# A change to a kernel

A Trainium2 kernel in raw Bass. Each change is traced through the code before it is run; then its result is given, and at the end why.

## The inputs

From the reference program:

~~~python
kernel_name = 'mk_prb_d1_jaxref_r4_9ba0bd'
~~~

The reference program's inputs, by name, type and shape:

~~~text
L0_attn_hidden_states: float32 [1, 2048, 512]
L0_attn_Wq: float32 [512, 384]
L0_attn_Wk: float32 [512, 384]
L0_attn_Wv: float32 [512, 768]
L0_attn_Wa: float32 [512, 6]
L0_attn_Wb: float32 [512, 6]
L0_attn_Wg: float32 [512, 768]
L0_attn_Wo: float32 [768, 512]
L0_attn_conv_wq: float32 [384, 4]
L0_attn_conv_wk: float32 [384, 4]
L0_attn_conv_wv: float32 [768, 4]
L0_attn_A_log: float32 [6]
L0_attn_dt_bias: float32 [6]
L0_attn_norm_weight: float32 [128]
L0_ffn_gate_cp: float32 [8134]
L0_ffn_up_cp: float32 [8134]
L0_ffn_down_cp: float32 [8134]
~~~

## The kernel

This version passes the check below. Parts that the changes do not touch are left out, as marked.

~~~python
import concourse.bass as bass
from concourse import mybir
from contextlib import ExitStack
import numpy as np
F32 = mybir.dt.float32
F16 = mybir.dt.float16
BF16 = mybir.dt.bfloat16
U8 = mybir.dt.uint8
ALU = mybir.AluOpType
ACT = mybir.ActivationFunctionType
T_ALL, D = 2048, 512
HB = D // 128
ST = 512
NST = T_ALL // ST
CH = 128
NCH = ST // CH
NH, DK, DV = 6, 64, 128
NPAIR = NH // 2
KD, VD = NH * DK, NH * DV
TAPS = 4
NQK = 2 * KD // 128
NV = VD // 128
NBLK = NQK + NV
WCOLS = 2 * KD + 2 * VD
EPS = 1e-5
INTER = 2048
IB = INTER // 128
SUB = 32
NSUB = CH // SUB
W_SCALE = 64.0
NCP = max(16, int(INTER * D / 128.9))
NCOL = INTER * D // 128
NCR = NCOL // 128
MID = 64
NW = 8
# ... lines 36 to 42 stand in the diff
KQ_HEADS = ((0, 2), (1, 3), (4,), (5,))
def spline_shapes():
    n = NCOL * 128
    t = np.linspace(0.0, NCP - 1.0, n, dtype=np.float64)
    i = np.clip(np.floor(t).astype(np.int64), 0, NCP - 2)
    first = i.reshape(NCOL, 128)[:, 0]
    knot = (i.reshape(NCOL, 128) == first[:, None]).sum(axis=1)
    step = (NCP - 1.0) / (n - 1)
    start = t.reshape(NCOL, 128)[:, 0] - first
    frac = (start + MID * step).astype(np.float32).reshape(128, NCR)
    powers = np.stack([((np.arange(128) - MID) * step) ** k for k in range(4)])
    hi = powers.astype(np.float16)
    lo = (powers - hi).astype(np.float16)
    shift = np.arange(NCOL) - first
    cuts = [0] + [int(c) for c in np.nonzero(np.diff(shift))[0] + 1] + [NCOL]
    runs = [(a, b, int(first[a])) for a, b in zip(cuts[:-1], cuts[1:])]
# ... lines 59 to 62 left out
def group_shapes(knot, start, powers, step):
# ... lines 64 to 84 left out
    hi = basis.astype(np.float16)
    own = kn[member].transpose(1, 0, 2).reshape(128, NG, 1)
    before = (own > sample.reshape(1, NG, NW)).reshape(128, NG * NW)
# ... lines 88 to 91 left out
class At:
    def __init__(self, reg, off):
        self.reg, self.off = reg, off
    def val(self, per, n):
        assert self.first() or self.off * per + n > 0
        return self.off * per + n if self.reg is None else self.reg * per + (self.off * per + n)
    def idx(self):
        return self.off if self.reg is None else self.reg + self.off
    def first(self):
        return self.reg is None and self.off == 0
class Steps:
    def __init__(self, per):
        self.per, self.n = per, 0
# ... lines 105 to 110 left out
def bank_uses():
# ... lines 112 to 141 left out
            order += [(6, ("QS", c, 0)), (7, ("QS", c, 1)), (4, ("dS", c)), (5, ("AU", c, 0)), (6, ("AU", c, 1))]
    per, table = [0] * 8, {}
    for bank, u in order:
# ... lines 145 to 172 stand in the diff
        self.pieces = [(A.Wk, 0, 0), (A.Wq, 0, KD)]
        self.pieces += [(A.Wg, 384 * i, 2 * KD + VD + 384 * i) for i in range(2)]
        self.pieces += [(A.Wv, 384 * i, 2 * KD + 384 * i) for i in range(2)]
    def parts(self, i):
        P = self.P
        if i < len(self.pieces):
            col = self.pieces[i][2]
            return (self.stage[i % NSTG].rearrange("p (b n) -> p b n", b=HB),
# ... lines 181 to 187 left out
    def load_piece(self, eng, i):
        if i >= NSTG:
            eng.wait_ge(self.lo_done, self.count(i - NSTG))
        if i < len(self.pieces):
            w, c0, _ = self.pieces[i]
# ... lines 193 to 197 left out
    def load_decay_weights(self, sp):
        sp.dma_start(self.ab_stage[:, :, 0:NH], self.A.Wa.rearrange("(b p) n -> p b n", p=128)).then_inc(self.ab_in, 16)
        sp.dma_start(self.ab_stage[:, :, NH:2 * NH], self.A.Wb.rearrange("(b p) n -> p b n", p=128)).then_inc(self.ab_in, 16)
    def load_small(self, sp):
        A, P, small_in = self.A, self.P, self.small_in
        sp.dma_start(P.dtb[:], A.dt_bias.partition_broadcast(128)).then_inc(small_in, 16)
        sp.dma_start(P.nega[:], A.A_log.partition_broadcast(128)).then_inc(small_in, 16)
# ... lines 205 to 207 left out
        sp.dma_start(P.taps[:, NQK:NBLK, :], A.cwv.rearrange("(b p) t -> p b t", p=128)).then_inc(small_in, 16)
        sp.dma_start(self.nw[:], A.nw.rearrange("(p a) -> p a", a=1)).then_inc(small_in, 16)
        sp.dma_start(self.frac[:, 0, :], A.frac).then_inc(small_in, 16)
    SMALL = 16 * (2 + 2 * NPAIR + 3)
    def pad_control_points(self, sp):
        A, scr, padded = self.A, self.scr, self.padded
        for m, cp in enumerate((A.gate_cp, A.up_cp, A.down_cp)):
            row = cp.rearrange("(a n) -> a n", a=1)
            sp.dma_start(scr.pad[m:m + 1, 1:1 + NCP], row).then_inc(padded, 16)
            sp.dma_start(scr.pad[m:m + 1, 0:1], row[:, 0:1]).then_inc(padded, 16)
            for e in range(2):
                sp.dma_start(scr.pad[m:m + 1, 1 + NCP + e:2 + NCP + e], row[:, NCP - 1:NCP]).then_inc(padded, 16)
    def gather_control_points(self, sp):
        scr, runs = self.scr, self.A.runs
        sp.wait_ge(self.padded, 12 * 16)
        for c0, c1, j0 in runs:
            src = bass.AP(tensor=scr.pad.tensor, offset=scr.pad.offset + j0,
# ... lines 225 to 240 stand in the diff
    def piece_high(self, act, i):
        act.wait_ge(self.staged[i % NSTG], 16 * (i // NSTG + 1))
        src, hi, _ = self.parts(i)
        if i == len(self.pieces):
            act.wait_ge(self.small_in, self.SMALL)
            self.nc.scalar.activation(self.nw_s[:], self.nw[:], ACT.Copy, scale=W_SCALE).then_inc(self.nw_ready, 1)
            act.wait_ge(self.nw_ready, 1)
        scale = W_SCALE if i < len(self.pieces) else self.nw_s[:]
        self.nc.scalar.activation(hi, src, ACT.Copy, scale=scale).then_inc(self.hi_done, 1)
    def decay_rates(self, act):
        P = self.P
# ... lines 252 to 255 left out
    def decay_weights_low(self, dve):
        dve.wait_ge(self.hi_done, 3)
        self.nc.vector.scalar_tensor_tensor(out=self.P.wab_lo[:], in0=self.ab_stage[:], scalar=W_SCALE, in1=self.P.wab_hi[:],
                                            op0=ALU.mult, op1=ALU.subtract).then_inc(self.lo_done, 1)
    def piece_low(self, dve, i):
        dve.wait_ge(self.hi_done, self.count(i))
        src, hi, lo = self.parts(i)
        scale = W_SCALE if i < len(self.pieces) else self.nw_s[:]
# ... lines 264 to 307 stand in the diff
        def made(ins):
            n[0] += 1
# ... lines 310 to 330 left out
def attend(nc, A, scr, P, nst=NST):
    uses, per = bank_uses()
    with ExitStack() as ctx:
        def sb(name, shape, dt=F32):
            return ctx.enter_context(nc.sbuf_tensor(name, shape, dt))
        def sem(name):
            return ctx.enter_context(nc.semaphore(name))
# ... lines 338 to 341 left out
        raw = sb("raw", [128, 3, ST + TAPS - 1])
        cv = sb("cv", [128, 2, ST])
# ... lines 344 to 359 left out
        inv = sb("inv", [128, 3, SUB * SUB])
# ... lines 361 to 394 left out
        halo_used, raw_ready, cv_ready, silu_done, sq_ready = (
            sem("halo_used"), sem("raw_ready"), sem("cv_ready"), sem("silu_done"), sem("sq_ready"))
# ... lines 397 to 404 left out
        prep = Preparation(nc, A, scr, P, sb, sem,
                           [BA[:, 0, NCHH // 2 * i:NCHH // 2 * (i + 1), :].rearrange("p i c -> p (i c)") for i in range(2)]
                           + [V[:, NCH // 2 * i:NCH // 2 * (i + 1), :, :].rearrange("p c h d -> p (c h d)") for i in range(2)],
                           inv[:].rearrange("p i c -> p (i c)"), W[:].rearrange("p i c -> p (i c)"), T1)
        late_full, late_done = sem("late_full"), sem("late_done")
        ODD = (slice(SUB, 2 * SUB), slice(3 * SUB, 4 * SUB))
        EVEN = (slice(0, SUB), slice(2 * SUB, 3 * SUB))
        TOP, BOTTOM = slice(0, 64), slice(64, 128)
# ... lines 413 to 419 stand in the diff
        x_v = A.x.rearrange("(s t p) d -> s p t d", t=NCH, p=128)
        y_v = scr.y.rearrange("(s t p) d -> s t p d", t=NCH, p=128)
        xr_v = A.x.rearrange("(s t p) d -> s t p d", t=NCH, p=128)
# ... lines 423 to 433 left out
        def _(pe):
# ... lines 435 to 445 left out
            def ln_transposes(s, tiles):
                if not s.first():
                    pe.wait_ge(downs.picked, NCH * (s.idx() - 1) + (2 if tiles[0] == 0 else 3))
# ... lines 449 to 508 left out
            def chunk_scores(s, c):
                if c == 0:
                    pe.wait_ge(silu_done, s.val(NBLK, NQK))
                for p, heads in enumerate(KQ_HEADS):
                    ps, f = claim(("KQ", c, p), s)
                    for k, h in enumerate(heads):
                        rows = slice(DK * (h % 2), DK * (h % 2) + DK)
# ... lines 516 to 524 left out
            def solve(s):
                pe.wait_ge(t32_step, s.val(T32_STEPS, T32_STEPS - 1))
                for k in range(NCH + 3):
# ... lines 528 to 554 left out
                    c, c2 = k - 2, k - 3
# ... lines 556 to 579 left out
            def state_products(s, c, name, which):
                out = [claim((name, c, hf), s) for hf in range(2)]
                for h in range(NH):
                    rows = slice(DK * (h % 2), DK * (h % 2) + DK)
# ... lines 584 to 717 left out
        def _(dve):
# ... lines 719 to 750 left out
            def link(ins):
                n = steps.next()
                ins.then_inc(dve_step, 1)
                dve.wait_ge(dve_step, n)
# ... lines 755 to 827 left out
            def invert_blocks(s):
                t32.start(s)
                def step(ins):
# ... lines 831 to 846 left out
                for j in range(SUB - 1):
                    n = SUB - 1 - j
                    todo = []
                    for k in range(2):
                        c0, c1 = half * k, min(half * (k + 1), j + 1)
# ... lines 852 to 975 left out
            def recur(b, c, following=None):
# ... lines 977 to 990 left out
                downs.pick(dve, NCH * b.idx() + c, SCRATCH)
                state(b, c)
                if following is not None and c == 0:
                    ln_moments(following)
# ... lines 995 to 1000 stand in the diff
                residual(b, NCH - 2)
                og_part(b, NCH - 1)
# ... lines 1003 to 1007 left out
            prep.piece_low(dve, 0)
# ... lines 1009 to 1013 left out
            dve.wait_ge(prep.small_in, prep.SMALL)
            dve.wait_ge(prep.nega_ready, 2)
            dve.wait_ge(prep.const_made, CONSTANTS)
# ... lines 1017 to 1042 left out
        def _(act):
            sc = nc.scalar
            def xn_high(s, tiles):
                if not s.first() and tiles[0] == 0:
                    act.wait_ge(spilled, s.val(32, 0))
                for t in tiles:
                    filled(act, ("ln", t), s)
                    ps, _ = out_of(("ln", t))
# ... lines 1051 to 1058 left out
            def gates(s, c, h):
# ... lines 1060 to 1063 left out
                ps, d = out_of(u)
                sc.activation(gate[:, c, 384 * h:384 * h + 384], ps[:, 0:384], ACT.Silu, scale=1.0 / W_SCALE).then_inc(d, 1)
            def raw_out(s, n):
# ... lines 1067 to 1072 stand in the diff
                    act.wait_ge(raw_ready, s.val(NBLK, n - 2))
                    if 3 <= n < NQK + 3:
                        act.wait_ge(cv_ready, s.val(NQK, n - 2))
                    else:
                        act.wait_ge(v_conv, s.val(NV, (n - 2 if n < 3 else n - NQK - 2)))
                sc.activation(raw[:, n % 3, TAPS - 1:], ps[:], ACT.Copy, scale=1.0 / W_SCALE).then_inc(d, 1)
            def v_taps(s, n):
                i = n - NQK
                ready(act, ("blk", n), s)
                act.wait_ge(silu_done, s.val(NBLK, n - 1))
# ... lines 1083 to 1091 left out
                act.wait_ge(raw_ready, s.val(NBLK, n + 1))
# ... lines 1093 to 1116 left out
            def decay_exps(s):
# ... lines 1118 to 1121 left out
                for r in range(2):
                    rows = slice(DK * r, DK * r + DK)
# ... lines 1124 to 1132 left out
            def take_diagonals(s, c):
# ... lines 1134 to 1138 left out
                for q in range(NSUB):
                    rows = slice(SUB * q, SUB * q + SUB)
                    ins = sc.activation(diag[rows, NH * c:NH * c + NH, :], BA[rows, 0, NH * c:NH * c + NH, rows], ACT.Copy)
                ins.then_inc(diag_ready, 1)
            def place_inverses(s):
                act.wait_ge(t32_step, s.val(T32_STEPS, T32_STEPS - 1))
                for q in range(2):
                    rows = slice(SUB * q, SUB * q + SUB)
# ... lines 1147 to 1219 left out
            def og_high(s, c):
                for hf in range(2):
                    u = ("OT", c, hf)
                    filled(act, u, s)
                    ps, _ = out_of(u)
# ... lines 1225 to 1267 left out
        def _(pool):
# ... lines 1269 to 1272 left out
            def spill(s):
# ... lines 1274 to 1276 left out
                pool.dma_start(scr.xl[s.idx()], x_lo[:].rearrange("p b c -> p (b c)")).then_inc(spilled, 16)
# ... lines 1278 to 1280 left out
            def halo(s, n):
                ready(pool, ("blk", n), s)
                g_.tensor_tensor(out=raw[:, n % 3, 0:TAPS - 1], in0=P.halo[:, n, :], in1=P.zeros[:], op=ALU.add).then_inc(halo_used, 1)
                pool.wait_ge(halo_used, s.val(NBLK, n + 1))
                g_.tensor_tensor(out=P.halo[:, n, :], in0=raw[:, n % 3, ST:ST + TAPS - 1], in1=P.zeros[:], op=ALU.add).then_inc(raw_ready, 1)
            def add_taps(s, n):
# ... lines 1287 to 1289 left out
                g_.tensor_tensor(out=c, in0=c, in1=tp[:, 0, :], op=ALU.add).then_inc(tap_step, 1)
# ... lines 1291 to 1293 left out
                g_.tensor_tensor(out=tp[:, 1, :], in0=tp[:, 1, :], in1=tp[:, 2, :], op=ALU.add).then_inc(tap_step, 1)
                pool.wait_ge(tap_step, s.val(2 * NV, 2 * i + 2))
                g_.tensor_tensor(out=c, in0=c, in1=tp[:, 1, :], op=ALU.add).then_inc(v_conv, 1)
            def square(s, n):
                pool.wait_ge(silu_done, s.val(NBLK, n + 1))
                src = kq[:, n % NPAIR, n // NPAIR, :]
                g_.tensor_tensor(out=square_of(n), in0=src, in1=src, op=ALU.mult).then_inc(sq_ready, 1)
            def masked_g(s, c):
                if c >= 2:
                    filled(pool, ("D", c - 2, 1), s)
                elif not s.first():
                    pool.wait_ge(downs.picked, NCH * s.idx())
                g_.tensor_tensor(out=gm[c % 2], in0=P.upto[:].unsqueeze(1).broadcast_to([128, NH, CH]),
                                 in1=g[:, c, :].unsqueeze(2).broadcast_to([128, NH, CH]), op=ALU.mult).then_inc(gm_ready, 1)
            def mask_weights(s, c):
                ready(pool, ("KQ", c, len(KQ_HEADS) - 1), s)
                a = BA[:, 1, NH * c:NH * c + NH, :]
                g_.tensor_tensor(out=a, in0=a, in1=P.upto[:].unsqueeze(1).broadcast_to([128, NH, CH]),
                                 op=ALU.mult).then_inc(a_masked, 1)
            def local(s):
                for n in range(NQK):
                    halo(s, n)
                    if n == 4:
                        pool.wait_ge(g_ready, s.val(1, 1))
# ... lines 1318 to 1327 stand in the diff
                                 op=ALU.pow).then_inc(nk_ready, 1)
                for c in range(NCH - 1):
                    mask_weights(s, c)
                halo(s, NQK)
                for n in range(NQK, NBLK):
                    add_taps(s, n)
                    if s.first() and n == NBLK - 3:
                        pool.wait_ge(prep.coef_out, prep.COEF_OUT)
                        g_.memset(W[:], 0.0).then_inc(prep.cleared, 1)
                mask_weights(s, NCH - 1)
# ... lines 1338 to 1355 stand in the diff
            prep.constants(pool)
            g_.memset(diag[:], 0.0).then_inc(prep.diag_cleared, 1)
# ... lines 1358 to 1360 left out
            for r in range(nst - 1):
                s, b = At(None, r + 1), At(None, r)
                beside(b, 0)
                ln_scale(s)
                norm_scale(b, 0)
# ... lines 1366 to 1376 stand in the diff
                beside(b, c)
                norm_scale(b, c)
            pool.wait_ge(og_ready, b.val(NCH, NCH))
            downs.low(pool, NCH * b.idx() + NCH - 1)
        @block.sync
        def _(sp):
# ... lines 1383 to 1406 left out
            prep.store_coefficients(sp)
            downs.load_powers(sp)
            samples.load_constants(sp)
            for r in range(nst - 1):
                s, b = At(None, r + 1), At(None, r)
                load_x(s, b)
# ... lines 1413 to 1434 stand in the diff
            sp.wait_ge(v_conv, b.val(NV, NV))
            sp.wait_ge(t32_step, b.val(T32_STEPS, 3))
            for c in range(2):
                downs.load(sp, NCH * b.idx() + c)
            for c in range(2, NCH):
                downs.load(sp, NCH * b.idx() + c)
# ... lines 1441 to 1448 left out
            sp.wait_ge(samples.kept, 32)
            sp.wait_ge(downs.down_stored, 32 * nst)
# ... lines 1451 to 1455 left out
def feed(nc, A, scr, nst=NST):
    with ExitStack() as ctx:
        def sb(name, shape, dt=F32):
            return ctx.enter_context(nc.sbuf_tensor(name, shape, dt))
        def sem(name):
            return ctx.enter_context(nc.semaphore(name))
# ... lines 1462 to 1470 left out
        dw = sb("dw", [128, IB, 2, D], F16)
# ... lines 1472 to 1476 left out
        it = sb("it", [128, 2, IB, ST], F16)
        its = (it[:], dn[:].rearrange("p i a d -> p (i a d)").rearrange("p (a i c) -> p a i c", a=2, i=IB))
# ... lines 1479 to 1482 left out
        member = sb("member", [128, IB], mybir.dt.uint32)
        ident = sb("fident", [128, 128])
# ... lines 1485 to 1491 stand in the diff
        moved = [sem(f"moved{n}") for n in range(MOVES)]
        gate_made, up_made, sg_ready, h_ready, hi_ready, it_ready = (
# ... lines 1494 to 1496 left out
        y_v = scr.y.rearrange("(s t p) d -> s t p d", t=NCH, p=128)
        o_v = A.out.rearrange("(n p) d -> n p d", p=128)
# ... lines 1499 to 1507 left out
        def _(sp):
            def load_x(s):
                if not s.first():
                    sp.wait_ge(feat_made, s.val(NP, 0))
                sp.dma_start(x_hi[:].rearrange("p b c -> p (b c)"), scr.xh[s.idx()]).then_inc(x_in, 16)
                sp.dma_start(x_lo[:].rearrange("p b c -> p (b c)"), scr.xl[s.idx()]).then_inc(x_in, 16)
            def move(s, n):
                g, b = n // HB, n % HB
                sp.wait_ge(feat_lo, s.val(NP, n + 1))
                for part, half in ((f_hi, 0), (f_lo, 64)):
                    sp.dma_start(f[half + NF * b:half + NF * (b + 1), s.idx() % 2, 8 * g:8 * g + 8, :],
                                 part[:, n % MOVES, :]).then_inc(moved[n % MOVES], 16)
# ... lines 1520 to 1523 left out
            for m in range(2):
                sp.dma_start(cf[:, m].rearrange("p c f -> p (c f)"), scr.cf[m]).then_inc(features_in, 16)
# ... lines 1526 to 1542 left out
        def _(pool):
# ... lines 1544 to 1548 left out
            def gather(out, g, src, arrived):
                pool.indirect_dma_start(out, None, src, bass.IndirectOffsetOnAxis(ap=member[:, g:g + 1], axis=0)
                                        ).then_inc(arrived, 16)
            g_.memset(ident[:], 0.0).then_inc(ident_made, 1)
            pool.wait_ge(ident_made, 1)
            g_.affine_select(out=ident[:], in_=ident[:], compare_op=ALU.not_equal, fill=1.0, base=0,
# ... lines 1555 to 1561 stand in the diff
        @block.tensor
        def _(pe):
            def features(s, n):
                g, b, ps = n // HB, n % HB, pf[n % 2]
# ... lines 1566 to 1574 left out
            def turn_coefficients(n):
                m, k0 = n % 2, 4 * (n // 2)
                flat = cf[:, m].rearrange("p c f -> p (c f)")
# ... lines 1578 to 1581 left out
            def gate_up(s, i, m):
                ps, made, read = ((pg[i % 2], gate_made, sg_ready), (pu[i % 2], up_made, h_ready))[m]
                if not (s.first() and i < 2):
                    pe.wait_ge(read, s.val(IB, i - 1))
# ... lines 1586 to 1589 left out
                    for n in range(MOVES):
                        pe.wait_ge(moved[n], s.val(32 * NG8, 32 * (i // 8 + 1)))
                moving = f[:, s.idx() % 2, i, :]
# ... lines 1593 to 1600 stand in the diff
                    pe.wait_ge(it_ready, s.val(IB, 4 * j + 4))
                ps, tok, inner = pd[t % 2], slice(CH * t, CH * t + CH), its[s.idx() % 2]
                for i in range(4 * j, 4 * j + 4):
                    nc.tensor.matmul(ps[:], inner[:, 0, i, tok], dw[:, i, 0, :], start=i == 0, stop=False)
                    nc.tensor.matmul(ps[:], inner[:, 0, i, tok], dw[:, i, 1, :], start=False, stop=False)
                    ins = nc.tensor.matmul(ps[:], inner[:, 1, i, tok], dw[:, i, 0, :], start=False, stop=i == IB - 1)
                if j == 3:
                    ins.then_inc(down_made, 1)
            def groups(s, before, following):
# ... lines 1610 to 1632 left out
        def _(act):
            sc = nc.scalar
            act.dma_start(member[:], A.member).then_inc(member_in, 16)
# ... lines 1636 to 1657 left out
            def groups(s, following):
# ... lines 1659 to 1675 left out
        def _(dve):
# ... lines 1677 to 1704 left out
            def groups(s, before, following):
# ... lines 1706 to 1727 left out
class Arrays:
    def __init__(self, aps, out, runs):
        self.x = aps["x"].rearrange("a t d -> (a t) d")
        self.out = out.rearrange("a t d -> (a t) d")
        self.Wq, self.Wk, self.Wv, self.Wg, self.Wo = (aps[n] for n in ("Wq", "Wk", "Wv", "Wg", "Wo"))
        self.Wa, self.Wb, self.A_log, self.dt_bias, self.nw = (aps[n] for n in ("Wa", "Wb", "A_log", "dt_bias", "nw"))
        self.cwq, self.cwk, self.cwv = (aps[n] for n in ("cwq", "cwk", "cwv"))
        self.gate_cp, self.up_cp, self.down_cp = (aps[n] for n in ("gate_cp", "up_cp", "down_cp"))
        self.frac, self.later, self.powers = (aps[n] for n in ("frac", "later", "powers"))
        self.basis_hi, self.basis_lo, self.offsets, self.picks, self.member = (
            aps[n] for n in ("basis_hi", "basis_lo", "offsets", "picks", "member"))
        self.runs = runs
class Scratch:
    def __init__(self, dram):
        self.pad, self.ctrl = dram("pad", [3, NCP + 3]), dram("ctrl_cols", [3, 5, NCOL])
        self.rows = dram("coef_rows", [INTER, ROW])
        self.grouped, self.cf = dram("coef_grouped", [128, IB, ROW]), dram("coef_features", [2, 128, NG * NF])
        self.coef = dram("coef_down", [2, 4, 2, NCOL], F16)
        self.down = dram("down_rows", [INTER, 2 * D], F16)
        self.y = dram("y_attn", [T_ALL, D])
        self.xh, self.xl = dram("xn_hi", [NST, 128, HB * ST], F16), dram("xn_lo", [NST, 128, HB * ST], F16)
class Samples:
# ... lines 1750 to 1788 stand in the diff
                sp.wait_ge(self.grouped[n], 16 * NCH)
        sp.dma_start(self.rows, self.scr.grouped.rearrange("p g n -> p (g n)")).then_inc(self.rows_in, 16)
        sp.dma_start(self.offset, self.A.offsets.rearrange("(c e) -> c e", e=NW).partition_broadcast(128)).then_inc(self.rows_in, 16)
    def keep(self, sp, m):
        sp.wait_ge(self.selected, 2 * (m + 1))
        sp.dma_start(self.scr.cf[m], self.cf.rearrange("p c f -> p (c f)")).then_inc(self.kept, 16)
    def batch(self, pool, m, c):
        g = self.nc.gpsimd
        def link(ins):
            self.n += 1
            ins.then_inc(self.sampled, 1)
            pool.wait_ge(self.sampled, self.n)
# ... lines 1801 to 1804 left out
        first = sum(self.BATCHES[:c])
        for step in range(first, first + self.BATCHES[c]):
# ... lines 1807 to 1816 left out
    def select(self, dve, m):
        dve.wait_ge(self.sampled, self.STEPS * (m + 1))
        v = self.nc.vector
        v.copy_predicated(self.cf[:, :, 4:8], self.past, self.cubic[:, :, m, 0, :]).then_inc(self.selected, 1)
        v.copy_predicated(self.cf[:, :, 8:NF], self.before, self.early).then_inc(self.selected, 1)
class Downs:
    def __init__(self, nc, A, scr, sb, sem, eg, diag, vT, inv):
        self.nc, self.A, self.scr = nc, A, scr
        halves = eg[:].rearrange("p a h c -> p (a h c)")[0:12, DV * NCH:].bitcast(F16)
        self.coef = halves.rearrange("k (n a c) -> k n a c", n=2, a=2)
        spare = diag[:].rearrange("p c i -> p (c i)")[:, 512:768]
        self.later_in = spare.bitcast(mybir.dt.uint32).rearrange("p (n w) -> p n w", n=2)
        self.later = spare.bitcast(U8).rearrange("p (n c) -> p n c", n=2)
        self.wt = vT[:, 0:2, :]
        self.dn = inv[:, 1:3, :].rearrange("p i c -> p (i c)").bitcast(F16).rearrange("p (b a n) -> p b a n", b=IB, a=2)
        self.powers = sb("powers", [12, 128], F16)
        self.coef_in, self.powers_in = [sem(f"coef_in{n}") for n in range(2)], sem("powers_in")
        self.poly_made, self.first_copied, self.picked, self.w_hi_made, self.w_made, self.down_stored = (
            sem(n) for n in ("poly_made", "first_copied", "picked", "w_hi_made", "w_made", "down_stored"))
    def load_powers(self, sp):
        sp.dma_start(self.powers[:], self.A.powers).then_inc(self.powers_in, 16)
    def load(self, sp, n):
        if n >= 2:
            sp.wait_ge(self.picked, n - 1)
        cols = slice(512 * n, 512 * (n + 1))
        for row, part in ((0, 0), (4, 0), (8, 1)):
            sp.dma_start(self.coef[row:row + 4, n % 2], self.scr.coef[part, :, :, cols]).then_inc(self.coef_in[n % 2], 16)
        sp.dma_start(self.later_in[:, n % 2, :], self.A.later[:, 128 * n:128 * (n + 1)]).then_inc(self.coef_in[n % 2], 16)
# ... lines 1845 to 1853 left out
    def first(self, act, n, banks):
        act.wait_ge(self.poly_made, n + 1)
        if n >= 2:
            act.wait_ge(self.w_made, n - 1)
        self.nc.scalar.activation(self.wt[:, n % 2, :], banks[0][:], ACT.Copy).then_inc(self.first_copied, 1)
# ... lines 1859 to 1875 left out
    def store(self, sp, b):
        sp.wait_ge(self.w_made, NCH * (b + 1))
        rows = self.scr.down.rearrange("(b p) (a n) -> p b a n", p=128, a=2)
        for a in range(2):
            sp.dma_start(rows[:, :, a, 128 * b:128 * b + 128], self.dn[:, :, a, :]).then_inc(self.down_stored, 16)
class Persistent:
    def __init__(self, sb):
        self.w_hi, self.w_lo = sb("w_hi", [128, HB, WCOLS], F16), sb("w_lo", [128, HB, WCOLS], F16)
        self.wo_hi, self.wo_lo = sb("wo_hi", [128, NH, D], F16), sb("wo_lo", [128, NH, D], F16)
        self.wab_hi, self.wab_lo = sb("wab_hi", [128, HB, 2 * NH], F16), sb("wab_lo", [128, HB, 2 * NH], F16)
        self.taps, self.dtb, self.nega = sb("taps", [128, NBLK, TAPS]), sb("dtb", [128, NH]), sb("nega", [128, NH])
        self.ident, self.ones, self.after, self.upto = (sb(n, [128, 128]) for n in ("ident", "ones", "after", "upto"))
        self.pair = sb("pair", [128, 2])
        self.mhalf, self.phalf = sb("mhalf", [128, NCH * NH]), sb("phalf", [128, NCH * NH])
        self.S, self.halo, self.zeros = (
            sb("S", [128, NPAIR, DV]), sb("halo", [128, NBLK, TAPS - 1]), sb("zeros", [128, TAPS - 1]))
def build(nc, A, nst=NST):
    def dram(name, shape, dt=F32):
        return nc.dram_tensor(name, shape, dt, kind="Internal").ap()
    scr = Scratch(dram)
    with ExitStack() as ctx:
        def sb(name, shape, dt=F32):
            return ctx.enter_context(nc.sbuf_tensor(name, shape, dt))
        P = Persistent(sb)
# ... lines 1900 to 1905 left out
def kernel(**inputs):
# ... lines 1907 to 1910 left out
    runs, consts = spline_shapes()
    arrays.update(consts)
    aps = {n: nc.dram_tensor(f"in_{n}", a.shape, mybir.dt.from_np(a.dtype), kind="ExternalInput").ap()
# ... lines 1914 to 1918 left out
~~~

## The check

Each version is built for the chip and then run in the instruction-level simulator with its race detector on. The run must end, and the outputs must be finite and agree with the reference within bounds. A version can fail by a data race, a semaphore race, a deadlock, NaN or inf, wrong values, a read of memory that it has not written, or a refusal by the build. The simulator fills memory that was never written with NaN and refuses most reads of bytes that still belong to an earlier tile. The race detector takes semaphore waits and drains, with what follows from them, as order. Queue order serves between TensorE's matmuls and transposes, except in the row-tile case below; on another engine it does not order a compute instruction's write after an earlier compute instruction's read, whatever the distance. It also counts as data races, when nothing orders them, two engines on one PSUM bank and 32-partition quadrant, reads included; two matmuls from different row tiles of one tiling mode into one bank and quadrant; and two Pool instructions in which different Q7 cores both read or both write the same 16 partitions, the cores being counted from each operand's start partition. A wait on an engine's compute instruction covers its earlier compute instructions. Most reads of SBUF or PSUM bytes last written under another tensor's name are refused, padding included.

## Change 1, to the kernel above

~~~diff
--- before.py
+++ after.py
@@ -36,7 +36,7 @@
 NF = 8 + NW
 NP = IB // 2
 NG8 = IB // 8
-ROW = HB * 3 * 2 * 4
+ROW = HB * 2 * 2 * 4
 HALF = NH // 2 * 128
 NG = IB * HB
 NSTG = 4
@@ -145,28 +145,72 @@
         table[u] = (bank, per[bank])
         per[bank] += 1
     return table, per
+class Cubics:
+    def __init__(self, nc, step, ctrl, frac, co, t, d):
+        self.nc, self.step, self.n = nc, step, 0
+        self.p = [ctrl[:, :, k:k + 2, :] for k in range(4)]
+        self.frac, self.c, self.t, self.d = frac, co, t, d
+        self.u = frac.unsqueeze(1).broadcast_to([128, ctrl.shape[1], 2, NCR])
+    def link(self, dve, ins):
+        self.n += 1
+        ins.then_inc(self.step, 1)
+        dve.wait_ge(self.step, self.n)
+    def slopes(self, dve):
+        v, link, stt = self.nc.vector, self.link, self.nc.vector.scalar_tensor_tensor
+        p0, p1, p2, p3 = self.p
+        c1, c2, c3 = self.c
+        t1, t2 = self.t
+        link(dve, v.tensor_scalar(self.frac[:, 1, :], self.frac[:, 0, :], -1.0, None, ALU.add))
+        link(dve, v.tensor_tensor(t1, p1, p2, ALU.subtract))
+        link(dve, v.tensor_tensor(t2, p3, p0, ALU.subtract))
+        link(dve, v.tensor_scalar(t2, t2, 0.5, None, ALU.mult))
+        link(dve, stt(out=c3, in0=t1, scalar=1.5, in1=t2, op0=ALU.mult, op1=ALU.add))
+        link(dve, v.tensor_tensor(t2, p2, p0, ALU.subtract))
+        link(dve, v.tensor_scalar(c1, t2, 0.5, None, ALU.mult))
+        link(dve, stt(out=t1, in0=p1, scalar=-2.5, in1=p0, op0=ALU.mult, op1=ALU.add))
+        link(dve, stt(out=t1, in0=p2, scalar=2.0, in1=t1, op0=ALU.mult, op1=ALU.add))
+        link(dve, stt(out=c2, in0=p3, scalar=-0.5, in1=t1, op0=ALU.mult, op1=ALU.add))
+    def shifted(self, dve):
+        v, link, stt = self.nc.vector, self.link, self.nc.vector.scalar_tensor_tensor
+        c1, c2, c3 = self.c
+        t1, t2 = self.t
+        d0, d1, d2, d3 = self.d
+        link(dve, v.tensor_tensor(t1, c3, self.u, ALU.mult))
+        link(dve, stt(out=d2, in0=t1, scalar=3.0, in1=c2, op0=ALU.mult, op1=ALU.add))
+        link(dve, v.tensor_tensor(t2, d2, c2, ALU.add))
+        link(dve, v.tensor_tensor(t2, t2, self.u, ALU.mult))
+        link(dve, v.tensor_tensor(d1, t2, c1, ALU.add))
+        link(dve, v.tensor_tensor(t1, t1, c2, ALU.add))
+        link(dve, v.tensor_tensor(t1, t1, self.u, ALU.mult))
+        link(dve, v.tensor_tensor(t1, t1, c1, ALU.add))
+        link(dve, v.tensor_copy(d3, c3))
+        link(dve, v.tensor_tensor(t1, t1, self.u, ALU.mult))
+        link(dve, v.tensor_tensor(d0, t1, self.p[1], ALU.add))
 class Preparation:
     def __init__(self, nc, A, scr, P, sb, sem, stage, spline, split, T1):
         self.nc, self.A, self.scr, self.P, self.T1 = nc, A, scr, P, T1
         self.stage = stage
         self.ab_stage = sb("ab_stage", [128, HB, 2 * NH])
         self.nw, self.nw_s = sb("nw", [128, 1]), sb("nw_s", [128, 1])
-        n, k = 3 * NCR, 0
+        k = 0
         def part(width):
             nonlocal k
             k += width
             return spline[:, k - width:k]
-        self.ctrl = part(5 * n).rearrange("p (m k r) -> p m k r", m=3, k=5)
-        self.co = part(6 * n).rearrange("p (k m a r) -> p k m a r", k=3, m=3, a=2)
-        self.t1, self.t2 = (part(2 * n).rearrange("p (m a r) -> p m a r", m=3, a=2) for _ in range(2))
+        self.ctrl = part(5 * NCR).rearrange("p (m k r) -> p m k r", m=1, k=5)
+        co = part(6 * NCR).rearrange("p (k m a r) -> p k m a r", k=3, m=1, a=2)
+        t = part(4 * NCR).rearrange("p (k m a r) -> p k m a r", k=2, m=1, a=2)
         self.frac = part(2 * NCR).rearrange("p (a r) -> p a r", a=2)
-        self.rows = split[:, 0:8 * n]
-        self.dcf = self.rows.rearrange("p (r m a k) -> p k m a r", k=4, m=3, a=2)
-        self.dsp = split[:, 8 * n:8 * n + 8 * NCR].bitcast(F16).rearrange("p (h a k r) -> p h (a k) r", h=2, k=4, a=2)
+        exact = part(8 * NCR)
+        self.exact = exact.rearrange("p (a k r) -> p (a k) r", a=2, k=4)
+        d = exact.rearrange("p (m a k r) -> p k m a r", m=1, a=2, k=4)
+        self.dsp = split[:, 0:8 * NCR].bitcast(F16).rearrange("p (h a k r) -> p h (a k) r", h=2, k=4, a=2)
+        self.cubics = Cubics(nc, sem("sp_step"), self.ctrl, self.frac, [co[:, k] for k in range(3)],
+                             [t[:, k] for k in range(2)], [d[:, k] for k in range(4)])
         self.staged = [sem(f"staged{i}") for i in range(NSTG)]
         self.ab_in, self.small_in, self.hi_done, self.lo_done = sem("ab_in"), sem("small_in"), sem("hi_done"), sem("lo_done")
         self.const_made, self.padded, self.gathered = sem("const_made"), sem("padded"), sem("gathered")
-        self.ctrl_in, self.sp_step, self.coef_out = sem("ctrl_in"), sem("sp_step"), sem("coef_out")
+        self.ctrl_in, self.coef_out = sem("ctrl_in"), sem("coef_out")
         self.nw_ready, self.nega_ready, self.coef_hi, self.coef_lo = (
             sem("nw_ready"), sem("nega_ready"), sem("coef_hi"), sem("coef_lo"))
         self.cleared, self.diag_cleared = sem("cleared"), sem("diag_cleared")
@@ -225,16 +269,14 @@
                           ap=[[NCP + 3, 3], [1, 5], [1, c1 - c0]])
             sp.dma_start(scr.ctrl[:, :, c0:c1], src, allow_slow_non_contiguous=c1 - c0 == 1).then_inc(self.gathered, 16)
         sp.wait_ge(self.gathered, 16 * len(runs))
-        for m in range(3):
-            sp.dma_start(self.ctrl[:, m, :, :], scr.ctrl[m].rearrange("k (q r) -> q k r", r=NCR)).then_inc(self.ctrl_in, 16)
+        sp.dma_start(self.ctrl[:, 0, :, :], scr.ctrl[2].rearrange("k (q r) -> q k r", r=NCR)).then_inc(self.ctrl_in, 16)
     def store_coefficients(self, sp):
         sp.wait_ge(self.coef_lo, 1)
-        sp.dma_start(self.scr.rows.rearrange("(q i) n -> q (i n)", q=128), self.rows).then_inc(self.coef_out, 16)
         for a in range(2):
             for part in range(2):
                 sp.dma_start(self.scr.coef[part, :, a, :].rearrange("k (q r) -> q k r", r=NCR),
                              self.dsp[:, part, 4 * a:4 * a + 4, :]).then_inc(self.coef_out, 16)
-    COEF_OUT = 16 * (1 + 4)
+    COEF_OUT = 16 * 4
     def decay_weights_high(self, act):
         act.wait_ge(self.ab_in, 32)
         self.nc.scalar.activation(self.P.wab_hi[:], self.ab_stage[:], ACT.Copy, scale=W_SCALE).then_inc(self.hi_done, 1)
@@ -264,44 +306,15 @@
         self.nc.vector.scalar_tensor_tensor(out=lo, in0=src, scalar=scale, in1=hi,
                                             op0=ALU.mult, op1=ALU.subtract).then_inc(self.lo_done, 1)
     def spline_coefficients(self, dve):
-        nc, ctrl, co, t1, t2, dcf, dsp = self.nc, self.ctrl, self.co, self.t1, self.t2, self.dcf, self.dsp
-        step = [0]
-        def link(ins):
-            step[0] += 1
-            ins.then_inc(self.sp_step, 1)
-            dve.wait_ge(self.sp_step, step[0])
+        v, hi, lo = self.nc.vector, self.dsp[:, 0], self.dsp[:, 1]
         dve.wait_ge(self.small_in, self.SMALL)
-        link(nc.vector.tensor_scalar(self.frac[:, 1, :], self.frac[:, 0, :], -1.0, None, ALU.add))
-        dve.wait_ge(self.ctrl_in, 48)
-        stt = nc.vector.scalar_tensor_tensor
-        p0, p1, p2, p3 = (ctrl[:, :, k:k + 2, :] for k in range(4))
-        u = self.frac.unsqueeze(1).broadcast_to([128, 3, 2, NCR])
-        c1, c2, c3 = (co[:, k, :, :, :] for k in range(3))
-        d0, d1, d2, d3 = (dcf[:, k, :, :, :] for k in range(4))
-        link(nc.vector.tensor_tensor(t1, p1, p2, ALU.subtract))
-        link(nc.vector.tensor_tensor(t2, p3, p0, ALU.subtract))
-        link(nc.vector.tensor_scalar(t2, t2, 0.5, None, ALU.mult))
-        link(stt(out=c3, in0=t1, scalar=1.5, in1=t2, op0=ALU.mult, op1=ALU.add))
-        link(nc.vector.tensor_tensor(t2, p2, p0, ALU.subtract))
-        link(nc.vector.tensor_scalar(c1, t2, 0.5, None, ALU.mult))
-        link(stt(out=t1, in0=p1, scalar=-2.5, in1=p0, op0=ALU.mult, op1=ALU.add))
-        link(stt(out=t1, in0=p2, scalar=2.0, in1=t1, op0=ALU.mult, op1=ALU.add))
-        link(stt(out=c2, in0=p3, scalar=-0.5, in1=t1, op0=ALU.mult, op1=ALU.add))
-        link(nc.vector.tensor_tensor(t1, c3, u, ALU.mult))
-        link(stt(out=d2, in0=t1, scalar=3.0, in1=c2, op0=ALU.mult, op1=ALU.add))
-        link(nc.vector.tensor_tensor(t2, d2, c2, ALU.add))
-        link(nc.vector.tensor_tensor(t2, t2, u, ALU.mult))
-        link(nc.vector.tensor_tensor(d1, t2, c1, ALU.add))
-        link(nc.vector.tensor_tensor(t1, t1, c2, ALU.add))
-        link(nc.vector.tensor_tensor(t1, t1, u, ALU.mult))
-        link(nc.vector.tensor_tensor(t1, t1, c1, ALU.add))
-        link(nc.vector.tensor_copy(d3, c3))
-        link(nc.vector.tensor_tensor(t1, t1, u, ALU.mult))
-        link(nc.vector.tensor_tensor(d0, t1, p1, ALU.add))
-        exact, hi, lo = self.rows.rearrange("p (r m x) -> p m x r", m=3, x=8)[:, 2], dsp[:, 0], dsp[:, 1]
-        nc.vector.tensor_scalar(hi, exact, W_SCALE, None, ALU.mult).then_inc(self.coef_hi, 1)
+        dve.wait_ge(self.ctrl_in, 16)
+        self.cubics.slopes(dve)
+        self.cubics.shifted(dve)
+        v.tensor_scalar(hi, self.exact, W_SCALE, None, ALU.mult).then_inc(self.coef_hi, 1)
         dve.wait_ge(self.coef_hi, 1)
-        stt(out=lo, in0=exact, scalar=W_SCALE, in1=hi, op0=ALU.mult, op1=ALU.subtract).then_inc(self.coef_lo, 1)
+        v.scalar_tensor_tensor(out=lo, in0=self.exact, scalar=W_SCALE, in1=hi,
+                               op0=ALU.mult, op1=ALU.subtract).then_inc(self.coef_lo, 1)
     def constants(self, pool):
         P, const_made = self.P, self.const_made
         n = [0]
@@ -413,7 +426,7 @@
         LATE_BANK = uses[("X2", 0)][0]
         downs = Downs(nc, A, scr, sb, sem, eg, diag, vT, inv)
         SCRATCH = bank[0:2]
-        samples = Samples(nc, A, scr, sb, sem, raw, cv, inv)
+        samples = Samples(nc, A, scr, sb, sem, raw, cv, inv, prep.gathered)
         block = ctx.enter_context(nc.Block())
         def square_of(n):
             return sq[:, n, :] if n < NPAIR else xb[:, n - NPAIR, :]
@@ -995,6 +1008,11 @@
                 if c == 1:
                     og_part(b, c - 1)
                 outputs(b, c)
+                if b.first() and c == 0:
+                    dve.wait_ge(samples.ctrl_in, 48)
+                    samples.cubics.slopes(dve)
+                if b.first() and c == 1:
+                    samples.cubics.shifted(dve)
             def outputs_end(b):
                 mean_squares(b, NCH - 1)
                 gated(b, NCH - 1)
@@ -1067,6 +1085,8 @@
                 u = ("blk", n)
                 filled(act, u, s)
                 ps, d = out_of(u)
+                if n == 0 and s.idx() == 1:
+                    act.wait_ge(samples.rows_out, 16)
                 if n == 0 and s.idx() >= 2:
                     act.wait_ge(samples.selected, 2 * (s.idx() - 1))
                 if not (s.first() and n < 3):
@@ -1318,10 +1338,14 @@
                         masked_g(s, 0)
                     if n >= 2:
                         square(s, n - 2)
+                    if s.idx() == 1:
+                        samples.gather(pool, range(4 + n, 5 + n))
                 masked_g(s, 1)
                 square(s, NQK - 2)
                 square(s, NQK - 1)
                 for c in range(2, NCH):
+                    if s.idx() == 1:
+                        samples.gather(pool, range(8 + c, 9 + c))
                     masked_g(s, c)
                 ready(pool, ("sums",), s)
                 g_.tensor_tensor(out=nk[:], in0=sums[:, 3 * NCHH:4 * NCHH], in1=P.phalf[:, 0:NCHH],
@@ -1338,18 +1362,24 @@
                 if s.first():
                     pool.wait_ge(prep.cleared, 1)
                 pool.wait_ge(a_masked, s.val(NCH, NCH))
+                if s.idx() == 1:
+                    samples.landed(pool, range(8, 12))
                 pool.wait_ge(t32_step, s.val(T32_STEPS, T32_STEPS))
                 for n, q in enumerate((2, 3, 0, 1)):
                     rows = slice(SUB * q, SUB * q + SUB)
                     g_.tensor_copy(W[rows, :, rows], Wc[rows, 0:NCHH, :]).then_inc(w_placed, 1)
                     pool.wait_ge(w_placed, s.val(NSUB, n + 1))
+                if s.idx() == 1:
+                    samples.gather(pool, range(12, IB), paced=True)
+                    samples.landed(pool, range(12, IB))
             def beside(b, c):
                 if c >= 1:
                     pool.wait_ge(og_ready, b.val(NCH, c))
                 if c >= 1:
                     downs.low(pool, NCH * b.idx() + c - 1)
                 if b.first():
-                    samples.gather(pool, c)
+                    if c == NCH - 1:
+                        samples.gather(pool, range(1, 3))
                 elif b.idx() < nst - 1:
                     samples.batch(pool, b.idx() - 1, c)
             s0 = At(None, 0)
@@ -1366,11 +1396,15 @@
                 for c in range(1, NCH - 1):
                     beside(b, c)
                     norm_scale(b, c)
+                if r == 0:
+                    samples.gather(pool, range(0, 1))
                 spill(s)
                 beside(b, NCH - 1)
                 norm_scale(b, NCH - 1)
                 pool.wait_ge(og_ready, b.val(NCH, NCH))
                 downs.low(pool, NCH * b.idx() + NCH - 1)
+                if r == 0:
+                    samples.gather(pool, range(3, 4))
                 local(s)
             b = At(None, nst - 1)
             for c in range(NCH):
@@ -1413,22 +1447,29 @@
                 sp.wait_ge(t32_step, b.val(T32_STEPS, 3))
                 for c in range(2):
                     downs.load(sp, NCH * b.idx() + c)
-                if r >= 1:
-                    sp.wait_ge(silu_done, b.val(NBLK, NBLK))
+                if r == 1:
+                    samples.group(sp, range(12, IB))
+                sp.wait_ge(silu_done, b.val(NBLK, NBLK))
+                if r == 0:
+                    samples.load_control(sp)
+                else:
                     samples.load_rows(sp, r - 1)
-                for c in range(NCH):
-                    if r == 0:
-                        samples.group(sp, c)
-                    if c < 2:
-                        downs.load(sp, NCH * b.idx() + 2 + c)
+                for c in range(2):
+                    downs.load(sp, NCH * b.idx() + 2 + c)
+                if r == 0:
+                    samples.store_rows(sp)
                 for c in range(NCH - 2):
                     store_y(b, c)
                     load_residual(b, c + 2)
+                if r == 0:
+                    samples.group(sp, range(0, 4))
                 downs.store(sp, b.idx())
                 if r >= 1:
                     samples.keep(sp, r - 1)
                 store_y(b, NCH - 2)
                 load_residual(s, 0)
+                if r == 0:
+                    samples.group(sp, range(4, 12))
                 store_y(b, NCH - 1)
                 load_residual(s, 1)
             b = At(None, nst - 1)
@@ -1485,7 +1526,7 @@
         member_in = sem("member_in")
         basis_in = sem("basis_in")
         x_in, y_in, y_out = sem("fx_in"), [sem(f"y_in{i}") for i in range(2)], [sem(f"out{i}") for i in range(2)]
-        down_in = sem("down_in")
+        down_in = [sem(f"down_in{j}") for j in range(2)]
         features_in, turned_made, ident_made = sem("features_in"), sem("turned_made"), sem("ident_made")
         turned_hi, turned_lo, hi_copied, lo_copied = sem("turned_hi"), sem("turned_lo"), sem("hi_copied"), sem("lo_copied")
         feat_made, feat_hi, feat_lo = sem("feat_made"), sem("feat_hi"), sem("feat_lo")
@@ -1555,7 +1596,9 @@
                              pattern=[[-1, 128]], channel_multiplier=1).then_inc(ident_made, 1)
             pool.wait_ge(member_in, 16)
             for g in range(IB):
-                gather(dw[:, g].rearrange("p a n -> p (a n)"), g, scr.down, down_in)
+                if g >= 2:
+                    pool.wait_ge(down_in[g % 2], 16 * (g // 2))
+                gather(dw[:, g].rearrange("p a n -> p (a n)"), g, scr.down, down_in[g % 2])
             for s in range(nst):
                 for t in range(NCH):
                     load_y(At(None, s), t)
@@ -1593,8 +1636,9 @@
                 nc.tensor.matmul(ps[:], c_hi[:, m, i, :], moving, start=True, stop=False)
                 nc.tensor.matmul(ps[:], c_lo[:, m, i, :], moving, start=False, stop=True).then_inc(made, 1)
             def down(s, t, j):
-                if s.first() and t == 0 and j == 0:
-                    pe.wait_ge(down_in, 16 * IB)
+                if s.first() and t == 0:
+                    for n in range(2):
+                        pe.wait_ge(down_in[n], 16 * (2 * j + 2))
                 if j == 0 and not (s.first() and t < 2):
                     pe.wait_ge(down_read, s.val(NCH, t - 1))
                 if t == 0:
@@ -1750,39 +1794,62 @@
     POINTS = 6
     STEPS = 2 + 2 * POINTS
     BATCHES = (4, 3, 3, 2)
-    def __init__(self, nc, A, scr, sb, sem, raw, cv, inv):
-        self.nc, self.A, self.scr = nc, A, scr
+    def __init__(self, nc, A, scr, sb, sem, raw, cv, inv, columns):
+        self.nc, self.A, self.scr, self.columns = nc, A, scr, columns
         self.member, self.piece = sb("member_of", [128, IB], mybir.dt.uint32), sb("piece", [128, NCH, ROW])
         self.picks = sb("picks", [128, NG * (NW + 4) // 4], mybir.dt.uint32)
         masks = self.picks[:].bitcast(U8)
         self.before = masks[:, 0:NG * NW].rearrange("p (c e) -> p c e", e=NW)
         self.past = masks[:, NG * NW:].rearrange("p (c k) -> p c k", k=4)
         self.rows = raw[:].rearrange("p a c -> p (a c)")[:, 0:IB * ROW]
-        self.cubic = self.rows.rearrange("p (c m a k) -> p c m a k", m=3, a=2, k=4)
+        self.cubic = self.rows.rearrange("p (c m a k) -> p c m a k", m=2, a=2, k=4)
         self.early, self.offset = (cv[:, n, :].rearrange("p (c e) -> p c e", e=NW) for n in range(2))
         self.cf = inv[:, 0, :].rearrange("p (c f) -> p c f", f=NF)
         self.consts_in, self.rows_in, self.sampled, self.selected, self.kept = (
             sem(n) for n in ("consts_in", "rows_in", "sampled", "selected", "kept"))
+        flat = cv[:].rearrange("p a c -> p (a c)")
+        self.ctrl = flat[:, 0:10 * NCR].rearrange("p (m k r) -> p m k r", m=2, k=5)
+        self.frac = flat[:, 10 * NCR:12 * NCR].rearrange("p (a r) -> p a r", a=2)
+        four = inv[:, 0, :].rearrange("p (k m a r) -> p k m a r", k=4, m=2, a=2)
+        t2 = flat[:, 12 * NCR:16 * NCR].rearrange("p (m a r) -> p m a r", m=2, a=2)
+        d = self.rows.rearrange("p (r m a k) -> p k m a r", m=2, a=2, k=4)
+        self.ctrl_in, self.cubic_done, self.rows_out = sem("rows_ctrl_in"), sem("cubic_step"), sem("rows_out")
+        self.cubics = Cubics(nc, self.cubic_done, self.ctrl, self.frac, [four[:, k] for k in range(3)],
+                             [four[:, 3], t2], [d[:, k] for k in range(4)])
         self.gathered = [sem(f"gathered{n}") for n in range(NCH)]
         self.grouped = [sem(f"grouped{n}") for n in range(NCH)]
         self.n = 0
     def load_constants(self, sp):
         sp.dma_start(self.member[:], self.A.member).then_inc(self.consts_in, 16)
         sp.dma_start(self.picks[:], self.A.picks).then_inc(self.consts_in, 16)
-    def gather(self, pool, c):
-        if c == 0:
-            pool.wait_ge(self.consts_in, 32)
-        for n in range(NCH):
-            g = NCH * c + n
-            if c >= 1:
-                pool.wait_ge(self.grouped[n], 16 * c)
-            pool.indirect_dma_start(self.piece[:, n, :], None, self.scr.rows,
+    def load_control(self, sp):
+        sp.wait_ge(self.columns, 16 * len(self.A.runs))
+        for m in range(2):
+            sp.dma_start(self.ctrl[:, m, :, :], self.scr.ctrl[m].rearrange("k (q r) -> q k r", r=NCR)).then_inc(self.ctrl_in, 16)
+        sp.dma_start(self.frac[:, 0, :], self.A.frac).then_inc(self.ctrl_in, 16)
+    CUBIC_STEPS = 10 + 11
+    def store_rows(self, sp):
+        sp.wait_ge(self.cubic_done, self.CUBIC_STEPS)
+        sp.dma_start(self.scr.rows.rearrange("(q i) n -> q (i n)", q=128), self.rows).then_inc(self.rows_out, 16)
+    def gather(self, pool, groups, paced=False):
+        for g in groups:
+            if g == 0:
+                pool.wait_ge(self.consts_in, 32)
+                pool.wait_ge(self.rows_out, 16)
+            elif paced:
+                pool.wait_ge(self.gathered[(g - 1) % NCH], 16 * ((g - 1) // NCH + 1))
+            if g >= NCH:
+                pool.wait_ge(self.grouped[g % NCH], 16 * (g // NCH))
+            pool.indirect_dma_start(self.piece[:, g % NCH, :], None, self.scr.rows,
                                     bass.IndirectOffsetOnAxis(ap=self.member[:, g:g + 1], axis=0)
-                                    ).then_inc(self.gathered[n], 16)
-    def group(self, sp, c):
-        for n in range(NCH):
-            sp.wait_ge(self.gathered[n], 16 * (c + 1))
-            sp.dma_start(self.scr.grouped[:, NCH * c + n, :], self.piece[:, n, :]).then_inc(self.grouped[n], 16)
+                                    ).then_inc(self.gathered[g % NCH], 16)
+    def landed(self, pool, groups):
+        for g in groups:
+            pool.wait_ge(self.gathered[g % NCH], 16 * (g // NCH + 1))
+    def group(self, sp, groups):
+        for g in groups:
+            sp.wait_ge(self.gathered[g % NCH], 16 * (g // NCH + 1))
+            sp.dma_start(self.scr.grouped[:, g, :], self.piece[:, g % NCH, :]).then_inc(self.grouped[g % NCH], 16)
     def load_rows(self, sp, m):
         if m == 0:
             for n in range(NCH):
~~~

### Trace

1. Hunks in order.
 - `ROW` becomes 4*2*2*4 = 64.
 - A new `Cubics` class is added, and `Preparation` handles only the down spline: `ctrl`, `co`, `t`, `frac` and `exact` in `inv`, `dsp` in `W`.
 - `load_control` work leaves prep (`ctrl_in` 16, `COEF_OUT` 64), and `spline_coefficients` calls `Cubics`.
 - `Samples` receives `prep.gathered`.
 - DVE runs `slopes` after `outputs(0,0)` and `shifted` after `outputs(0,1)`.
 - ACT waits `rows_out` in `raw_out`.
 - Pool gathers move: g=0 before the spill, 1–2 in `beside(0,3)`, 3 before `local(1)`, 4–11 within it, 12–15 after the W placement.
 - SP order is changed to match.
 - Feed: `down_in` becomes two semaphores, with paced gathers and per-j PE waits.
 - `Samples` gains `ctrl`, `frac`, `cubics`, `load_control`, `store_rows` and `landed`.

2. Sizes. NCOL = 2048*512/128 = 8192, so NCR = 64. Prep takes 5+6+4+2+8 = 25 parts of 64, which is 1600 floats; `inv` holds 3*1024 = 3072. `dsp` takes 512 floats of `W` as 1024 halves = 2*2*4*64. In `Samples`, `cv` holds 2*512 = 1024: ctrl 640, frac 640..768, t2 768..1024. `four` takes 16*64 = 1024, exactly `inv[:,0,:]`. `rows` takes 16*64 = 1024 of raw's 3*515 = 1545. `scr.rows` viewed as q=128 gives 16*64 = 1024. All fit, and no SBUF tensor grows; `piece` shrinks.

3. Is the order inside `exact` right? `exact` is "(a k) r", and `d` views the same bytes as `p (m a k r) -> p k m a r` with m=1. `dsp[:, part, 4a:4a+4]` then picks the k values of one a, as `scr.coef[part,:,a,:]` wants. For samples, `d` is `p (r m a k)`; row q*16+i of `scr.rows` is 64 floats, four r of 16. `cubic` reads `(c m a k)` with m=2, so c = 64 = NG. The layouts agree.

4. Arithmetic. `slopes` makes ten linked instructions: frac, t1, t2, t2, c3, t2, c1, t1, t1, c2. `shifted` makes eleven. `CUBIC_STEPS = 10 + 11` matches. The formulas are those removed. `shifted` needs c1–c3, frac, p1 and fresh t1, t2, so t1 need not survive between the calls. Operands keep three free dims, all in SBUF at partition 0. Every link waits on its own step, so no DVE read is left unordered.

5. Can the control load into `cv` meet an old reader at block 0? SP does `sp.wait_ge(silu_done, b.val(NBLK, NBLK))` first, and silu consumes the convolution results. The DVE writes `raw` only after `dve.wait_ge(samples.ctrl_in, 48)`, three DMAs of 16. The chain runs from raw readers (DVE taps through `cv_ready`, ACT's `v_taps`, Pool's `halo` through `raw_ready`) into `silu_done`, then SP, then `ctrl_in`. That orders the writes in `d`.

6. `inv[:,0,:]` in the outputs phase of block 0: readers of the inverses sit in left-out lines, so `place_inverses` cannot be checked directly. Printed lines show `cf` on the same bytes in the same phase of blocks 1 and 2, and `dn` on `inv[:,1:3]`. The outputs come after the solve that consumes the inverses, so DVE's writes should follow. Whether an exact chain exists for block 0 stays with unseen lines.

7. Who next writes `raw`? `raw_out(s=1, n=0)` now does `act.wait_ge(samples.rows_out, 16)`, which covers the store's read. n=1 and n=2 follow on ACT after that wait. Pool's `halo` first does `ready(pool, ("blk", n), s)`, after ACT's evacuation. `cv` for block 1 is written after `raw_ready` of block 1, so after `shifted` too. `store_rows` waits for step 21, and `d` wrote all 1024 floats under raw's own name. No unwritten byte is read.

8. SP order at r=0: downs 0 and 1, silu wait, control load, downs 2 (picked ≥ 1), downs 3 (picked ≥ 2), `store_rows` (step 21), stores of y 0 and 1 with residual 2 and 3, group 0–3. Does DVE need something SP issues after `store_rows` before `shifted`? `shifted` follows `outputs(0,1)`; residuals lag two tiles, so `outputs(0,1)` wants none. Picks 0 and 1 have their loads. Those waits resolve.

9. Pool: gather 0 waits `rows_out` after `norm_scale(b,2)`, whose mean squares come on DVE after `outputs(0,1)`. It waits on nothing later in Pool's stream. Gather 3 sits after `og_ready` 4, which needs residuals issued before `group(0..4)`. So SP's group 0–3 completes, and `downs.store`, y 2 and the next residual follow.

10. Slots of `piece` by hand. g=4 waits `grouped[0]` ≥ 16, from group 0. g=8 (n=4 in `local(1)`) waits ≥ 32, from group 4, which SP issues after y 2 of block 0. g=9 is n=5; g=10 and 11 come at c=2 and 3. g=12 waits ≥ 48, from group 8, and, paced, `gathered[3]` ≥ 48, from g=11. g=15 waits `gathered[2]` ≥ 64, from g=14. Each semaphore has one DMA in flight per slot, so no wait is met by mixed increments, the hazard the Trainium skill's DMA page warns of.

11. SP holds y 3 and residual (1,1) behind group 11, which needs Pool near the end of its scores. Does `local(1)` need either? The tile-3 residual was loaded earlier, and (1,1) is for block 1's outputs. The down store is issued before. At r=1, group 12–15 follows the `t32_step` 3 wait, while Pool's gathers 12–15 need only groups 8–11. `load_rows(0)` then waits `grouped` at 64 on all four. No cycle is visible; `load_x`'s own waits are left out.

12. Feed. Gather g waits `down_in[g%2]` ≥ 16*(g//2): g=2 waits 16, g=15 waits 112. PE for j=0 waits 32 on both (g 0–3), for j=3 waits 128 (g up to 15). Only one DMA per semaphore is in flight, so each value means a definite set landed. Later t inherit the waits by PE order.

13. Removed waits: prep's 48 becomes 16 for one DMA; `COEF_OUT` is 64 for four stores, still guarding `memset(W)`. Prep's `frac` read is after `small_in`. `scr.ctrl` for m=0,1 is covered by the `columns` wait.

14. Weighing: no fault found in printed lines. The riskiest new access is DVE's writes into `raw` and `inv[:,0]` during block 0, closed for `raw` by `dve.wait_ge(samples.ctrl_in, 48)` behind the silu wait and by `rows_out` before `raw_out`. Residual doubt lies in unseen `inv` readers and SP order. The forecast is a pass.

Verdict before the run: it passes the check (chance of passing: 80 in 100).

### Result

The version passed the check. It also gave the right result on a Trainium2 chip.

## Why change 1 passed

A near version failed with a semaphore race:

~~~text
SemaphoreRace: Pool (I-9249) waits for semaphore $208 down_in0 >= 16, which can be met by Pool (I-9243) (incremented it to 16) and also by Pool (I-9246) (incremented it to 32): on hardware the wait may pass after either.
~~~

From that version to this one:

~~~diff
--- before.py
+++ after.py
@@ -1527,5 +1527,5 @@
         basis_in = sem("basis_in")
         x_in, y_in, y_out = sem("fx_in"), [sem(f"y_in{i}") for i in range(2)], [sem(f"out{i}") for i in range(2)]
-        down_in = [sem(f"down_in{j}") for j in range(IB // 4)]
+        down_in = [sem(f"down_in{j}") for j in range(2)]
         features_in, turned_made, ident_made = sem("features_in"), sem("turned_made"), sem("ident_made")
         turned_hi, turned_lo, hi_copied, lo_copied = sem("turned_hi"), sem("turned_lo"), sem("hi_copied"), sem("lo_copied")
@@ -1598,6 +1598,6 @@
             for g in range(IB):
                 if g >= 2:
-                    pool.wait_ge(down_in[(g - 2) // 4], 16 * ((g - 2) % 4 + 1))
-                gather(dw[:, g].rearrange("p a n -> p (a n)"), g, scr.down, down_in[g // 4])
+                    pool.wait_ge(down_in[g % 2], 16 * (g // 2))
+                gather(dw[:, g].rearrange("p a n -> p (a n)"), g, scr.down, down_in[g % 2])
             for s in range(nst):
                 for t in range(NCH):
@@ -1638,5 +1638,6 @@
             def down(s, t, j):
                 if s.first() and t == 0:
-                    pe.wait_ge(down_in[j], 64)
+                    for n in range(2):
+                        pe.wait_ge(down_in[n], 16 * (2 * j + 2))
                 if j == 0 and not (s.first() and t < 2):
                     pe.wait_ge(down_read, s.val(NCH, t - 1))
~~~

The added pacing in `feed` is where this could most easily have broken. With `if g >= 2` two gathers are in flight at once, and a wait on one of them is sound only if every increment of its semaphore that the wait does not count is ordered after the wait or after the increments that it counts.

The near version counted by fours. Gathers 0 and 1 both went to `down_in[g // 4]`, which is `down_in[0]`, and gather 2 waited there for 16. The message says that `down_in0 >= 16` can be met by I-9243 or by I-9246; these are likely gathers 0 and 1, with I-9249 the wait before gather 2. This is the DMA page's rule: one semaphore per in-flight slot, since increments of two DMAs in flight mix.

Here `gather(..., down_in[g % 2])` separates them. Gather 2 waits for 16 on `down_in[0]`, where only gather 0 has incremented; gather 3 waits for 16 on `down_in[1]`, from gather 1; gather 15 waits for 112, from gathers 1 to 13 odd. Each semaphore has one gather outstanding.

PE waits `16 * (2 * j + 2)` on both: 32 covers groups 0 to 3, 128 all sixteen. The kernel before the change had one `down_in` and no pacing, but waited only for the full `16 * IB`, which no subset meets.

The trace in hindsight. The forecast was right. Step 12 decided the place that the near run exposes: its 16 for gather 2, 112 for gather 15, 32 for j=0 and 128 for j=3 all recount, and so does its one gather in flight per semaphore. Step 10's counts for `piece` (16, 32, 48, 64) recount too. Step 14 named the `raw` and `inv` writes as riskiest; no run shown broke there. Steps 6, 8, 9 and 11 rested partly on left-out lines: the readers of `inv`, the residual waits, the order on DVE, and `load_x`. The pass settles those doubts for the simulator, and the chip run gave the right result.

To carry over. When DMAs on one queue are paced by waiting for earlier ones, list which of them are in flight at each wait and check that no two share the semaphore waited on, unless the wait is for their full sum or each increment that it does not count is ordered after the wait or after the increments that it counts.
